# A change to a kernel

A Trainium2 kernel in raw Bass. Each change is traced through the code before it is run; then its result is given, and at the end why.

## The inputs

From the reference program:

~~~python
kernel_name = 'mk_hybrid_d1_jaxref_r8_3297d6'
~~~

The reference program's inputs, by name, type and shape:

~~~text
L0_attn_a_x: float32 [8, 256, 128]
L0_attn_a_W_qkv: float32 [384, 128]
L0_attn_a_b_qkv: float32 [384]
L0_attn_a_W_out: float32 [128, 128]
L0_attn_a_b_out: float32 [128]
L0_attn_b_attention_mask: float32 [4, 128]
L0_attn_b_rel_embeddings: float32 [64, 128]
L0_attn_b_Wq: float32 [128, 128]
L0_attn_b_bq: float32 [128]
L0_attn_b_Wk: float32 [128, 128]
L0_attn_b_bk: float32 [128]
L0_attn_b_Wv: float32 [128, 128]
L0_attn_b_bv: float32 [128]
L0_attn_b_Wo: float32 [128, 128]
L0_attn_b_bo: float32 [128]
L0_attn_b_ln_scale: float32 [128]
L0_attn_b_ln_bias: float32 [128]
L0_ffn_W_base: float32 [128, 128]
L0_ffn_b_base: float32 [128]
L0_ffn_Wd1: float32 [8, 128, 32]
L0_ffn_bd1: float32 [8, 32]
L0_ffn_Wd2: float32 [8, 32, 128]
L0_ffn_bd2: float32 [8, 128]
L0_ffn_Wa_down: float32 [8, 128, 64]
L0_ffn_ba_down: float32 [8, 64]
L0_ffn_Wa_up: float32 [8, 64, 128]
L0_ffn_ba_up: float32 [8, 128]
~~~

## The kernel

This version passes the check below. Parts that the changes do not touch are left out, as marked.

~~~python
from contextlib import ExitStack
import numpy as np
import concourse.bass as bass
from concourse import mybir
from concourse.alu_op_type import AluOpType as ALU
F32 = mybir.dt.float32
BF16 = mybir.dt.bfloat16
ACT = mybir.ActivationFunctionType
AX = mybir.AxisListType
P = 128
D = 128
NH = 16
DH = D // NH
SEQ = 256
NB = 2
NT = NB * SEQ // P
TOK = NB * SEQ
HC = 4
NG = NB * 2
NCH = NG * NH // HC
BH = NB * NH
VC = 32
PARTS = 3
KS = PARTS * PARTS * DH
NE, HE, R = 8, 32, 64
SELW = R + D + 1
SPAN, MAX_REL = 32, 64
NIDX = 32
CEN_C, CEN_P = SPAN + SPAN // 2 - 1, SPAN - SPAN // 2 + 1
EPS_LN, EPS_B = 1e-5, 1e-7
SCALE_A = 1.0 / float(np.sqrt(np.float32(DH)))
SCALE_B = 1.0 / float(np.sqrt(np.float32(3 * DH)))
RELW = 2 * SEQ
def relative_buckets():
    rel = np.arange(-(SEQ - 1), SEQ)
    mid = SPAN // 2
    a = np.where((rel < mid) & (rel > -mid), mid - 1, np.abs(rel)).astype(np.float32)
    steps = np.log(a / np.float32(mid)) / np.log(np.float32((MAX_REL - 1) / mid)) * np.float32(mid - 1)
    log_pos = np.ceil(steps.astype(np.float32)) + mid
    return np.where(a <= mid, a, log_pos * np.sign(rel)).astype(np.int32)
def constant_table():
    bucket = dict(zip(range(-(SEQ - 1), SEQ), relative_buckets()))
    order_c = list(range(0, 16)) + list(range(48, 64))
    order_p = list(range(0, 17)) + list(range(49, 64))
    ohc = np.zeros((P, RELW), np.float32)
    ohp = np.zeros((P, RELW), np.float32)
    for r, _ in bucket.items():
        c = int(np.clip(bucket[r] + SPAN, 0, 2 * SPAN - 1))
        p = int(np.clip(-bucket[-r] + SPAN, 0, 2 * SPAN - 1))
        for part in range(PARTS):
            if c != CEN_C:
                ohc[part * NIDX + order_c.index(c), SEQ - 1 - r] = 1.0
            if p != CEN_P:
                ohp[part * NIDX + order_p.index(p), SEQ - 1 + r] = 1.0
    mask = np.zeros((P, NH), np.float32)
    for p in range(P):
        h = p % NH
        mask[p, (h % 4) * 4 + h // 4] = 1.0
    iota = np.broadcast_to(np.arange(NE, dtype=np.float32), (P, NE))
    return np.ascontiguousarray(np.concatenate([np.eye(P, dtype=np.float32), mask, iota, ohc, ohp], axis=1))
C_ID, C_MASK = 0, P
C_IOTA = C_MASK + NH
CW = C_IOTA + NE
class Signal:
    def __init__(self, sem, keys, step=1):
        self.sem, self.step = sem, step
        self.place = {k: n + 1 for n, k in enumerate(keys)}
        assert len(self.place) == len(keys)
    def at(self, key):
        return self.place[key] * self.step
PAIRS = 8 // NB
CHUNKS = [(L, p, i) for L in "ab" for p in range(PAIRS) for i in range(NCH)]
NUMBER = {c: g for g, c in enumerate(CHUNKS)}
POS = 8
DJ = 8
def group(n):
    L, p, i = CHUNKS[HC * n]
    m = i // HC
    return (L, p, m // 2, m % 2) if L == "a" else (L, p, m % 2, m // 2)
def front_steps(L, p):
    slots = [[("norm1", L, p)], [], [("norm2", L, p)], [("xt", L, p)], [],
             [("q", L, p)], [("k", L, p)]]
    if L == "b":
        for n in range(POS + 1):
            slots.append(([("att", p, n)] if n < POS else []) + ([("att_late", p, n - 1)] if n else []))
    return slots + [[("split1", L, p)], [("v", L, p)], [("split2", L, p), ("load_qk", L, p)]]
def ffn_steps(s, p):
    slots = [[("norm1", s, p)], [], [("norm2", s, p)], [("xt", s, p)], [], [("h", s, p, 0)], [("h", s, p, 1)], []]
    slots += [[("rec", s, p, e)] + ([("square", s, p, e - 1)] if e else []) for e in range(NE)]
    slots += [[("square", s, p, NE - 1)], [("loss", s, p)]] + [[("pick", s, p, n)] for n in range(4)]
    slots += [[("act", s, p)], [], [("ffo", s, p)]]
    if s == "g":
        slots.append([("store", p)])
    return slots
def inner_steps(p):
    return [[("norm1", "n", p)], [], [("norm2", "n", p), ("inner", p)], []]
BANK_JOBS = ("xt", "q", "k", "att", "v", "h", "rec", "loss", "act", "ffo", "OB", "OT", "OP")
JOB_GAP, ATT_GAP = 1, 2
def make_plan():
    last = PAIRS - 1
    assert PAIRS == 4
    sides = {
        ("a", 0): [(0, front_steps("a", 1))],
        ("a", 1): [(0, front_steps("a", 2)), (20, ffn_steps("f", 0))],
        ("a", 2): [(0, front_steps("a", 3))],
        ("a", 3): [(0, front_steps("b", 0)), (0, ffn_steps("f", 1))],
        ("b", 0): [(6, front_steps("b", 1)), (0, ffn_steps("f", 2))],
        ("b", 1): [(22, inner_steps(0)), (0, front_steps("b", 2)), (0, ffn_steps("f", 3))],
        ("b", 2): [(22, inner_steps(1)), (0, front_steps("b", 3)), (0, ffn_steps("g", 0))],
        ("b", 3): [(22, inner_steps(2)), (0, ffn_steps("g", 1)), (0, ffn_steps("g", 2))],
    }
    plan = [s for slot in front_steps("a", 0) for s in slot] + [("v_copy", "a", 0)]
    due = []
    done = set()
    count = start = last_job = 0
    side = []
    def emit(steps, side):
        nonlocal count, due, last_job
        plan.extend(steps)
        count += 1
        steps_due = [s for when, s in sorted(d for d in due if d[0] <= count)]
        plan.extend(steps_due)
        due = [d for d in due if d[0] > count]
        for s in steps:
            if s[0] == "PV" and s[3] % HC == HC - 1:
                n = NUMBER[s[1:]] // HC
                plan.append(("OM", n))
                due += [(count + 3, ("OB", n)), (count + 6, ("OT", n)), (count + 9, ("OP", n))]
        for step in steps_due:
            if step[0] in BANK_JOBS:
                last_job = count
        if side:
            jobs = [s[0] for s in side[0][1] if s[0] in BANK_JOBS]
            gap = ATT_GAP if jobs == ["att"] else JOB_GAP
            if count - start >= side[0][0] and (not jobs or count - last_job >= gap):
                plan.extend(side.pop(0)[1])
                if jobs:
                    last_job = count
    def weigh(g):
        if g < 0 or g in done:
            return []
        done.add(g)
        nxt = [("v_copy",) + CHUNKS[g + 1][:2]] if g % NCH == NCH - 1 and g + 1 < len(CHUNKS) else []
        return [("PV",) + CHUNKS[g]] + nxt
    turned = set()
    def turn(g):
        if g < 0 or g in turned:
            return []
        turned.add(g)
        return [("T",) + CHUNKS[g]]
    for L in "ab":
        for p in range(PAIRS):
            start = count
            side = [(0, slot) for _, slot in side]
            side += [(first, slot) for first, slots in sides[L, p] for slot in slots]
            for i in range(NCH):
                g = NUMBER[L, p, i]
                if L == "b" and i % (NCH // 2) == 0:
                    jobs = [(p, i * 2 // NCH, c, j) for c in "cp" for j in range(DJ)]
                    for m, key in enumerate(jobs):
                        emit([("D",) + key], side)
                        if m == 1:
                            emit(turn(g - 1), side)
                        if m == 3:
                            emit(weigh(g - 2), side)
                        if m == 6:
                            emit(weigh(g - 1), side)
                emit([("S", L, p, i)], side)
                for steps in (turn(g - 1), weigh(g - 2)):
                    if steps:
                        emit(steps, side)
    emit(turn(len(CHUNKS) - 1), side)
    emit(weigh(len(CHUNKS) - 2), side)
    emit(weigh(len(CHUNKS) - 1), side)
    while due:
        emit([], side)
    for _, slot in side:
        plan.extend(slot)
    for slot in inner_steps(last) + ffn_steps("g", last):
        plan.extend(slot)
    return plan
def build(nc, t):
    with ExitStack() as ctx:
        def sb(name, shape, dt=F32):
            return ctx.enter_context(nc.sbuf_tensor(name, shape, dt))
        def sem(name):
            return ctx.enter_context(nc.semaphore(name))
        cst = sb("cst", [P, CW])
        ident = cst[:, C_ID:C_ID + P]
        iota = cst[:, C_IOTA:C_IOTA + NE]
        oh_c = sb("oh_c", [P, RELW], BF16)
        oh_p = sb("oh_p", [P, RELW], BF16)
        ones = sb("ones", [P, P])
        neg_half = sb("neg_half", [P, NT])
        wq, wk, wv, wo = ({L: sb(f"{n}_{L}", [P, D]) for L in "ab"} for n in ("wq", "wk", "wv", "wo"))
        bq, bk = ({L: sb(f"{n}_{L}", [P, 1]) for L in "ab"} for n in ("bq", "bk"))
        bv, bo = ({L: sb(f"{n}_{L}", [P, D]) for L in "ab"} for n in ("bv", "bo"))
        centre = sb("centre", [P, 2])
        ln_s, ln_b = sb("ln_s", [P, D]), sb("ln_b", [P, D])
        pos_w = {y: sb(f"pos_w_{y}", [P, 4, NIDX, 4]) for y in "cp"}
        w_base = sb("w_base", [P, D])
        wd1 = sb("wd1", [P, NE, HE])
        bd1 = sb("bd1", [P, 2])
        wd2 = sb("wd2", [P, NE, D])
        bd2 = sb("bd2", [P, NE])
        w_all = sb("w_all", [P, NE, SELW])
        x = sb("x", [P, PAIRS, NT, D])
        xn = sb("xn", [P, 2, NT, D])
        xnT = sb("xnT", [P, TOK])
        stats = sb("stats", [P, NT, 6])
        mv = sb("mv", [P, NT, 2])
        ve = sb("ve", [P, NT])
        rstd = sb("rstd", [P, NT])
        parts = sb("parts", [P, PARTS * 2 * TOK], BF16)
        qk_parts = parts[:].rearrange("p (s n t) -> p s n t", s=PARTS, n=2)
        att_parts = parts[:].rearrange("p (n s g t) -> p n s g t", n=2, s=PARTS, g=2)
        v = sb("v", [P, NT, NH, VC])
        stack_0 = sb("stack_0", [KS, 2, NB, NH, SEQ], BF16)
        prob = sb("prob", [P, 2, HC, SEQ])
        probT = sb("probT", [P, 2, HC, 2, P])
        qk = sb("qk", [P, 2, TOK])
        rest = sb("rest", [P, 2, TOK])
        pos_rest = rest[:].rearrange("p n (g t) -> p n g t", g=2)
        hT, diff = qk, rest
        nmax = sb("nmax", [P, 2, HC])
        nbias = sb("nbias", [P, 2, HC])
        rsum = sb("rsum", [P, 2, NH])
        rinv = sb("rinv", [P, 2, NH])
        o_sb = sb("o_sb", [P, NH, DH])
        oT = sb("oT", [P, P])
        o_turned = sb("o_turned", [P, HC, P])
        plain = sb("plain", [P, 2, TOK])
        new_v = plain[:, 0, :].rearrange("p (t h d) -> p t h d", t=NT, h=NH)
        ffn_xn = plain[:, 1, :].rearrange("p (t n) -> p t n", t=NT)
        att = {y: sb(f"att_{y}", [PARTS * NIDX, NB, NH, SEQ], BF16) for y in "cp"}
        c2p = sb("c2p", [P, 2, BH, P])
        p2c = sb("p2c", [P, BH, SEQ])
        stack_1 = c2p[:].rearrange("p a b c -> p (a b c)").bitcast(BF16).rearrange(
            "p (n b h t) -> p n b h t", n=2, b=NB, h=NH)[0:KS]
        stacks = [stack_0[:], stack_1]
        tables = c2p[:].rearrange("p a b c -> p (a b c)")[:, 0:2 * RELW]
        aT = sb("aT", [R + 1, TOK])
        w_sel = sb("w_sel", [P, NB, SELW])
        loss_p = sb("loss_p", [P, NB, NE])
        lmin, lkey, kmin, onehot = (sb(n, s) for n, s in (
            ("lmin", [P, NB]), ("lkey", [P, NB, NE]), ("kmin", [P, NB]), ("onehot", [P, NB, NE])))
        spare = p2c[:].rearrange("p a b -> p (a b)")
        rel_sb = spare[0:2 * SPAN, 0:D]
        relT = spare[:, D:D + 2 * SPAN]
        posT = spare[:, 2 * D:2 * D + 2 * SPAN]
        dpos = {c: spare[:, (3 + k) * D:(3 + k) * D + NIDX] for k, c in enumerate("cp")}
        rows = {n: spare[:, (5 + k) * D:(6 + k) * D] for k, n in enumerate(("q", "k", "v", "o"))}
        raw = {n: spare[:, (9 + k) * D:(10 + k) * D] for k, n in enumerate("qk")}
        ps_s = [ctx.enter_context(nc.psum_tensor(f"ps_s{n}", [P, 512], F32)) for n in range(3)]
        ps_t = [ctx.enter_context(nc.psum_tensor(f"ps_t{n}", [P, 512], F32)) for n in range(2)]
        ps_o = ctx.enter_context(nc.psum_tensor("ps_o", [P, 512], F32))
        ps_m = [ctx.enter_context(nc.psum_tensor(f"ps_m{n}", [P, 512], F32)) for n in range(2)]
        q_dram = nc.dram_tensor("q_scratch", (NB, PARTS, PARTS, P, SEQ), BF16, kind="Internal").ap()
        k_dram = nc.dram_tensor("k_scratch", (NB, PARTS, P, SEQ), BF16, kind="Internal").ap()
        att_dram = nc.dram_tensor("att_scratch", (2, NB, PARTS, P, 4 * SEQ), BF16, kind="Internal").ap()
# ... lines 261 to 267 left out
        def column(name):
            return t[name].rearrange("(h d u) -> d h u", d=DH, u=1)
        def everywhere(name):
            return t[name].rearrange("(u n) -> u n", u=1).to_broadcast([P, D])
# ... lines 272 to 287 left out
        loads_zeroed = [
# ... lines 289 to 292 left out
            (aT[R:R + 1, 0:D], t["L0_ffn_b_base"].rearrange("(u n) -> u n", u=1)),
        ] + [(wd2[HE * (e % 4):HE * (e % 4 + 1), e, :], t["L0_ffn_Wd2"][e]) for e in range(NE)]
        ctx.enter_context(nc.allow_non_contiguous_dma(reason="bias vectors laid out one element per partition"))
        with nc.Block() as block:
# ... lines 297 to 315 left out
            def _(pool):
# ... lines 317 to 323 left out
                nc.gpsimd.tensor_tensor(
                    w_all[R:R + 1, :, R:R + D], w_all[R:R + 1, :, R:R + D],
                    aT[R:R + 1, 0:D].rearrange("u (e n) -> u e n", e=1).to_broadcast([1, NE, D]),
                    ALU.add).then_inc(s_bb, 1)
                pool.wait_ge(s_bb, 1)
# ... lines 329 to 331 left out
            def _(pe):
                pe.wait_ge(s_cst, 32)
                pe.wait_ge(s_rows, 16 * 4)
                for k, n in enumerate("qkvo"):
                    ins = nc.tensor.transpose(ps_m[0][:, k * P:(k + 1) * P], rows[n], ident)
                ins.then_inc(s_tr, 1)
                pe.wait_ge(s_load, 16 * len(loads))
                nc.tensor.transpose(ps_o[:, 0:2 * SPAN], rel_sb, ident[0:2 * SPAN, 0:2 * SPAN]).then_inc(s_tr, 1)
                pe.wait_ge(s_trc, 5)
                pe.wait_ge(s_perm, 2)
                nc.tensor.matmul(ps_t[0][:, 0:2 * SPAN], wk["b"][:], relT, start=True, stop=True).then_inc(s_tr, 1)
# ... lines 343 to 375 left out
        def order(*kinds):
            return [s[1:] for s in plan if s[0] in kinds]
        def signal(name, keys, step=1):
            return Signal(sem(name), list(keys), step)
        s_jobs = [s + (half,) for s in plan if s[0] in ("S", "D") for half in range(2)]
        score_keys = [s[1:] for s in s_jobs if s[0] == "S"]
        m_jobs = [s for s in plan if s[0] in ("xt", "q", "k", "att", "v", "h", "rec", "loss", "act", "ffo", "OB", "OT", "OP")
                  and not (s[0] == "att" and s[2] >= POS)]
        s_place = {s: n for n, s in enumerate(s_jobs)}
        m_place = {s: n for n, s in enumerate(m_jobs)}
        fronts = order("q")
        norms, turns = order("norm2"), order("xt")
        ffns = order("loss")
        n_groups = len(CHUNKS) // HC
        parts_stored = {b: signal(f"parts_stored{b}", [k + (n,) for k in fronts for n in range(1 + PARTS)], 16) for b in range(NB)}
# ... lines 391 to 397 left out
        values_weighed = signal("values_weighed", CHUNKS)
        stats_done = signal("stats_done", [k + (n,) for k in order("norm1") for n in range(2 * NT)])
        variance_done = signal("variance_done", order("norm1"))
        root_done = signal("root_done", order("norm1"))
        normed = signal("normed", [k + (n,) for k in norms for n in range(NT)])
        bias_added = signal("bias_added", [s[1:] for s in plan if (s[0] == "xt" and s[1] in "ab") or (s[0] == "norm1" and s[1] == "n")])
        xnT_ready = signal("xnT_ready", turns)
        plain_ready = signal("plain_ready", [(p, n) for L, p in fronts if L == "b" for n in range(2)])
# ... lines 406 to 421 left out
        def t_engine(chunk, hh):
            if hh == 0:
                return "dve"
            return "act" if chunk[0] == "b" or chunk[2] % 2 == 0 else "dve"
# ... lines 426 to 433 left out
        diff_ready = signal("diff_ready", order("rec"))
        losses_ready = signal("losses_ready", order("square"))
        choice_step = signal("choice_step", [k + (n,) for k in ffns for n in range(5)])
        expert_added = signal("expert_added", [k + (b, e) for k in ffns for e in range(NE) for b in range(NB)])
        adapter_hidden_ready = signal("adapter_hidden_ready", [k + (b,) for k in ffns for b in range(NB)])
        ffn_added = signal("ffn_added", ffns)
        inner_norm_step = signal("inner_norm_step", [(p, n) for p in range(PAIRS) for n in range(2)])
        def before(keys, key):
            n = keys.index(key)
            return keys[n - 1] if n else None
        last_ffn_before, last_front_before = {}, {}
        seen_ffn = seen_front = None
        for kind, *key in plan:
            if kind == "norm1" and key[0] != "n":
                last_ffn_before[tuple(key)], last_front_before[tuple(key)] = seen_ffn, seen_front
                if key[0] in "fg":
# ... lines 450 to 452 left out
        def last_chunk_of_group(n):
            return CHUNKS[HC * n + HC - 1]
        def take_s(pe, job):
            n = s_place[job]
            if n >= 3:
                kind, *key = s_jobs[n - 3]
                key = tuple(key)
                if kind == "S":
                    read_out = probs_ready if key[0] == "a" else scores_summed
                else:
                    read_out, key = (spread_by_act if key[4] else spread_by_dve), key[:4]
                pe.wait_ge(read_out.sem, read_out.at(key))
            return ps_s[n % 3]
        def score_bank(job):
            return ps_s[s_place[job] % 3]
        def small_bank(*job):
            return ps_m[m_place[job] % 2]
        def take_m(pe, job):
            n = m_place[job]
            if n >= 2:
                kind, *key = m_jobs[n - 2]
                key = tuple(key)
                if kind in ("q", "k"):
                    read_out = qk_ready_a if key[0] == "a" else plain_ready
                    key = (key[1], "qk".index(kind))
                elif kind == "loss":
                    read_out, key = choice_step, key + (1,)
                elif kind == "act":
# ... lines 481 to 484 left out
                else:
                    read_out = {"xt": xnT_ready, "att": pos_rest_ready, "v": new_v_ready, "h": hidden_ready,
                                "rec": diff_ready, "ffo": ffn_added}[kind]
                pe.wait_ge(read_out.sem, read_out.at(key))
            return ps_m[n % 2]
        def spread_views(k, half):
            p, qt, c, j = k
            src = score_bank(("D",) + k + (half,))[:].rearrange("p (n b) -> p b n", b=BH)
            first = j * 32 + half * 16
            if c == "c":
                return c2p[:, j // 4, :, first % P:first % P + 16], src
            return p2c[:, :, first:first + 16], src
        def stack(L, p):
            return stacks[p % 2 if L == "a" else 0]
        def last_reader_of_stack(L, p):
            if L == "a":
                return ("a", p - 2, NCH - 1) if p >= 2 else None
            return ("b", p - 1, NCH - 1) if p else ("a", PAIRS - 2 + PAIRS % 2, NCH - 1)
# ... lines 503 to 508 left out
        with nc.Block() as block:
            @block.sync
            def _(sp):
                def store_qk(L, p, b):
                    sp.wait_ge(part3_ready.sem, part3_ready.at((L, p, b)))
                    sp.wait_ge(part2_ready.sem, part2_ready.at((L, p, b)))
                    if before(fronts, (L, p)):
                        sp.wait_ge(stack_loaded[b].sem, stack_loaded[b].at(before(fronts, (L, p)) + (PARTS,)))
                    parts_of = [qk_parts[:, :, n, b * SEQ:(b + 1) * SEQ] for n in range(2)]
                    sp.dma_start(k_dram[b].rearrange("j p t -> p j t"), parts_of[1]).then_inc(parts_stored[b].sem, 16)
                    for j in range(PARTS):
                        sp.dma_start(q_dram[b, :, j].rearrange("i p t -> p i t"), parts_of[0]).then_inc(parts_stored[b].sem, 16)
                def load_qk(L, p, b):
                    q_stack, k_stack = (stack(L, p)[:, n] for n in range(2))
                    sp.wait_ge(parts_stored[b].sem, parts_stored[b].at((L, p, PARTS)))
                    if b == 0 and last_reader_of_stack(L, p):
                        sp.wait_ge(score_bank_filled.sem, score_bank_filled.at(("S",) + last_reader_of_stack(L, p) + (1,)))
                    for i in range(PARTS):
                        sp.dma_start(
                            k_stack[i * PARTS * DH:(i + 1) * PARTS * DH, b].rearrange("r h t -> r (h t)"),
                            k_dram[b].rearrange("j (d h) t -> (j d) (h t)", d=DH)).then_inc(stack_loaded[b].sem, 16)
                    sp.dma_start(
                        q_stack[:, b].rearrange("r h t -> r (h t)"),
                        q_dram[b].rearrange("i j (d h) t -> (i j d) (h t)", d=DH)).then_inc(stack_loaded[b].sem, 16)
                def store_positions(p, n):
                    c, b, half = n // 4, n // 2 % 2, n % 2
                    sp.wait_ge(pos_part3_ready.sem, pos_part3_ready.at((p, n)))
                    sp.wait_ge(pos_part2_ready.sem, pos_part2_ready.at((p, n)))
                    if p and n == 0:
                        sp.wait_ge(pos_stack_loaded["c"].sem, pos_stack_loaded["c"].at((p - 1, NB - 1)))
                        sp.wait_ge(pos_stack_loaded["p"].sem, pos_stack_loaded["p"].at((p - 1, NB - 1)))
                    sp.dma_start(att_dram[c, b].rearrange("s p t -> p s t")[:, :, half * 2 * SEQ:(half + 1) * 2 * SEQ],
                                 att_parts[:, n % 2].rearrange("p s g t -> p s (g t)")).then_inc(
                                     pos_parts_stored[n % 2].sem, 16)
                def load_positions(p):
                    if p:
                        sp.wait_ge(score_bank_filled.sem, score_bank_filled.at(("D", p - 1, 1, "p", DJ - 1, 1)))
                    for c in "cp":
                        for b in range(NB):
                            n = 4 * "cp".index(c) + 2 * b
                            for half in range(2):
                                sp.wait_ge(pos_parts_stored[half].sem, pos_parts_stored[half].at((p, n + half)))
                            sp.dma_start(att[c][:, b].rearrange("r h t -> r (h t)"),
                                         att_dram["cp".index(c), b].rearrange("s (i a) t -> (s i) (a t)", a=4)).then_inc(
                                             pos_stack_loaded[c].sem, 16)
                for kind, *key in plan:
                    if kind == "att_late":
                        store_positions(*key)
                    elif kind == "split2":
                        for b in range(NB):
                            store_qk(*key, b)
                        if key[0] == "b":
                            load_positions(key[1])
                    elif kind == "load_qk":
                        for b in range(NB):
                            load_qk(*key, b)
                    elif kind == "store":
                        (p,) = key
# ... lines 567 to 570 left out
            def _(pe):
                def turn_xn(s, p):
                    src = ffn_xn if s in "fg" else xn[:, p % 2]
                    pe.wait_ge(normed.sem, normed.at((s, p, NT - 1)))
                    bank = take_m(pe, ("xt", s, p))
                    for k in range(NT):
                        ins = nc.tensor.transpose(bank[:, k * P:(k + 1) * P], src[:, k, :], ident)
                    ins.then_inc(small_bank_filled.sem, 1)
                def project(which, L, p):
                    pe.wait_ge(xnT_ready.sem, xnT_ready.at((L, p)))
                    bank = take_m(pe, (which, L, p))
                    w = wq[L] if which == "q" else wk[L]
                    nc.tensor.matmul(bank[:], w[:], xnT[:], start=True, stop=True).then_inc(small_bank_filled.sem, 1)
                def project_v(L, p):
                    bank = take_m(pe, ("v", L, p))
                    for k in range(NT):
                        ins = nc.tensor.matmul(bank[:, k * P:(k + 1) * P], xnT[:, k * P:(k + 1) * P],
                                               wv[L][:], start=True, stop=True)
                    ins.then_inc(small_bank_filled.sem, 1)
                def position_terms(p, n):
                    c, b, half = n // 4, n // 2 % 2, n % 2
                    pe.wait_ge(plain_ready.sem, plain_ready.at((p, c)))
                    bank = take_m(pe, ("att", p, n))
                    for g in range(2):
                        ins = nc.tensor.matmul(bank[:, g * SEQ:(g + 1) * SEQ],
                                               pos_w["cp"[c]][:, 2 * half + g].rearrange("p i h -> p (i h)"),
                                               plain[:, c, b * SEQ:(b + 1) * SEQ], start=True, stop=True)
                    ins.then_inc(small_bank_filled.sem, 1)
# ... lines 599 to 670 left out
                def turn_back(n):
                    pe.wait_ge(out_moved.sem, out_moved.at(n))
                    bank = take_m(pe, ("OB", n))
                    for c in range(HC):
                        ins = nc.tensor.transpose(bank[:, c * P:(c + 1) * P], o_turned[:, c, :], ident)
                    ins.then_inc(small_bank_filled.sem, 1)
                def turn_out(n):
                    pe.wait_ge(heads_out_ready.sem, heads_out_ready.at(n))
                    bank = take_m(pe, ("OT", n))
                    nc.tensor.transpose(bank[:, 0:P], o_sb[:].rearrange("p h d -> p (h d)"),
                                        ident).then_inc(small_bank_filled.sem, 1)
                def project_out(n):
                    pe.wait_ge(outT_ready.sem, outT_ready.at(n))
                    bank = take_m(pe, ("OP", n))
                    nc.tensor.matmul(bank[:, 0:P], oT[:], wo[group(n)[0]][:], start=True, stop=True).then_inc(small_bank_filled.sem, 1)
                def hidden(s, p, j):
                    pe.wait_ge(xnT_ready.sem, xnT_ready.at((s, p)))
                    bank = take_m(pe, ("h", s, p, j))
                    nc.tensor.matmul(bank[:], wd1[:, 4 * j:4 * j + 4, :].rearrange("p e h -> p (e h)"),
                                     xnT[:], start=True, stop=True).then_inc(small_bank_filled.sem, 1)
                def reconstruct(s, p, e):
                    pe.wait_ge(hidden_ready.sem, hidden_ready.at((s, p, e // 4)))
                    bank = take_m(pe, ("rec", s, p, e))
                    nc.tensor.matmul(bank[:], wd2[:, e, :], hT[:, e // 4, :],
                                     start=True, stop=True).then_inc(small_bank_filled.sem, 1)
                def sum_losses(s, p):
                    pe.wait_ge(losses_ready.sem, losses_ready.at((s, p, NE - 1)))
                    bank = take_m(pe, ("loss", s, p))
                    nc.tensor.matmul(bank[:, 0:NB * NE], ones[:], loss_p[:].rearrange("p b e -> p (b e)"),
                                     start=True, stop=True).then_inc(small_bank_filled.sem, 1)
                def adapter_down(s, p):
                    bank = take_m(pe, ("act", s, p))
                    for b in range(NB):
                        pe.wait_ge(expert_added.sem, expert_added.at((s, p, b, NE - 1)))
                        ins = nc.tensor.matmul(bank[0:R, b * SEQ:(b + 1) * SEQ], w_sel[:, b, 0:R],
                                               xnT[:, b * SEQ:(b + 1) * SEQ], start=True, stop=True)
                    ins.then_inc(small_bank_filled.sem, 1)
                def ffn_out(s, p):
                    bank = take_m(pe, ("ffo", s, p))
                    pe.wait_ge(adapter_hidden_ready.sem, adapter_hidden_ready.at((s, p, NB - 1)))
                    for k in range(NT):
                        nc.tensor.matmul(bank[:, k * P:(k + 1) * P], xnT[:, k * P:(k + 1) * P], w_base[:],
                                         start=True, stop=False)
                        ins = nc.tensor.matmul(bank[:, k * P:(k + 1) * P], aT[:, k * P:(k + 1) * P],
                                               w_sel[0:R + 1, k // 2, R:R + D], start=False, stop=True)
                    ins.then_inc(small_bank_filled.sem, 1)
                do = {"S": scores, "T": turn_probs, "PV": weigh_values, "D": spread_positions, "OB": turn_back,
                      "OT": turn_out, "OP": project_out, "xt": turn_xn, "v": project_v, "h": hidden,
                      "rec": reconstruct, "loss": sum_losses, "act": adapter_down, "ffo": ffn_out}
                for kind, *key in plan:
                    if kind in ("q", "k"):
# ... lines 722 to 728 left out
            def _(act):
                def copy_xt(s, p):
                    bank = small_bank("xt", s, p)
                    act.wait_ge(small_bank_filled.sem, small_bank_filled.at(("xt", s, p)))
                    last = before(turns, (s, p))
                    if last:
                        job = ("v",) + last if last[0] in "ab" else ("ffo",) + last
                        act.wait_ge(small_bank_filled.sem, small_bank_filled.at(job))
                    nc.scalar.copy(xnT[:], bank[:]).then_inc(xnT_ready.sem, 1)
                def copy_qk(which, L, p):
# ... lines 739 to 742 left out
                    if L == "a":
                        if last:
                            act.wait_ge(rest_ready.sem, rest_ready.at(last + (NB - 1,)))
                        if last_ffn_before[L, p]:
                            act.wait_ge(small_bank_filled.sem, small_bank_filled.at(("rec",) + last_ffn_before[L, p] + (NE - 1,)))
                        nc.scalar.activation(qk[:, n, :], bank[:], ACT.Identity,
                                             bias=(bq, bk)[n]["a"][:]).then_inc(qk_ready_a.sem, 1)
                    else:
                        if n == 0:
                            act.wait_ge(v_ready.sem, v_ready.at(last))
                        elif last_ffn_before[L, p]:
                            act.wait_ge(small_bank_filled.sem, small_bank_filled.at(("xt",) + last_ffn_before[L, p]))
                        nc.scalar.activation(plain[:, n, :], bank[:], ACT.Identity,
                                             bias=(bq, bk)[n]["b"][:]).then_inc(plain_ready.sem, 1)
                def split1(L, p):
                    for b in range(NB):
                        cols = slice(b * SEQ, (b + 1) * SEQ)
                        ready = qk_ready_a if L == "a" else qk_ready_b
                        act.wait_ge(ready.sem, ready.at((p, 1)))
                        if before(fronts, (L, p)):
                            act.wait_ge(parts_stored[b].sem, parts_stored[b].at(before(fronts, (L, p)) + (PARTS,)))
                        if L == "b" and b == 0:
                            for m in range(2):
                                act.wait_ge(pos_parts_stored[m].sem, pos_parts_stored[m].at((p, POS - 2 + m)))
                        nc.scalar.copy(qk_parts[:, 0, :, cols], qk[:, :, cols]).then_inc(part1_ready.sem, 1)
                def split2(L, p):
                    for b in range(NB):
                        cols = slice(b * SEQ, (b + 1) * SEQ)
                        act.wait_ge(rest_ready.sem, rest_ready.at((L, p, b)))
                        nc.scalar.copy(qk_parts[:, 1, :, cols], rest[:, :, cols]).then_inc(part2_ready.sem, 1)
                def position_part1(p, n):
                    bank = small_bank("att", p, n)
                    act.wait_ge(small_bank_filled.sem, small_bank_filled.at(("att", p, n)))
                    if n >= 2:
                        act.wait_ge(pos_parts_stored[n % 2].sem, pos_parts_stored[n % 2].at((p, n - 2)))
                    elif n == 0:
                        for b in range(NB):
                            act.wait_ge(parts_stored[b].sem, parts_stored[b].at(before(fronts, ("b", p)) + (PARTS,)))
                    nc.scalar.copy(att_parts[:, n % 2, 0], bank[:].rearrange("p (g t) -> p g t", g=2)).then_inc(pos_part1_ready.sem, 1)
                def position_part2(p, n):
                    act.wait_ge(pos_rest_ready.sem, pos_rest_ready.at((p, n)))
                    nc.scalar.copy(att_parts[:, n % 2, 1], pos_rest[:, n % 2]).then_inc(pos_part2_ready.sem, 1)
                def spread_out(p, qt, c, j):
                    earlier = chunk_before_half[p, qt] + (1,)
                    act.wait_ge(score_bank_filled.sem, score_bank_filled.at(("S",) + earlier))
                    if earlier[0] == "b":
                        act.wait_ge(scores_summed.sem, scores_summed.at(earlier))
                    act.wait_ge(score_bank_filled.sem, score_bank_filled.at(("D", p, qt, c, j, 1)))
                    nc.scalar.copy(*spread_views((p, qt, c, j), 1)).then_inc(spread_by_act.sem, 1)
# ... lines 792 to 809 left out
                def move_probs(L, p, i):
                    g = NUMBER[L, p, i]
                    for hh in range(2):
                        if t_engine((L, p, i), hh) == "act":
                            act.wait_ge(probs_turned.sem, probs_turned.at((L, p, i, hh)))
                            if g >= 2:
                                act.wait_ge(values_weighed.sem, values_weighed.at(CHUNKS[g - 2]))
                            nc.scalar.copy(probT[:, g % 2, 2 * hh:2 * hh + 2],
                                           ps_t[hh][:].rearrange("p (a b c) -> p a b c", a=2, b=2)).then_inc(moved_by["act"].sem, 1)
                def move_out(n):
                    act.wait_ge(values_weighed.sem, values_weighed.at(last_chunk_of_group(n)))
                    if n:
                        act.wait_ge(small_bank_filled.sem, small_bank_filled.at(("OB", n - 1)))
                    nc.scalar.copy(o_turned[:].rearrange("p c t -> p (c t)"), ps_o[:]).then_inc(out_moved.sem, 1)
                def copy_out(n):
                    bank = small_bank("OT", n)
                    act.wait_ge(small_bank_filled.sem, small_bank_filled.at(("OT", n)))
                    if n:
                        act.wait_ge(small_bank_filled.sem, small_bank_filled.at(("OP", n - 1)))
                    nc.scalar.copy(oT[:], bank[:, 0:P]).then_inc(outT_ready.sem, 1)
                def hidden(s, p, j):
                    bank = small_bank("h", s, p, j)
                    if j == 0:
                        act.wait_ge(rest_ready.sem, rest_ready.at(last_front_before[s, p] + (NB - 1,)))
                        if last_ffn_before[s, p]:
                            act.wait_ge(small_bank_filled.sem, small_bank_filled.at(("rec",) + last_ffn_before[s, p] + (NE - 1,)))
                    act.wait_ge(small_bank_filled.sem, small_bank_filled.at(("h", s, p, j)))
                    nc.scalar.activation(hT[:, j, :], bank[:], ACT.Relu, bias=bd1[:, j:j + 1]).then_inc(hidden_ready.sem, 1)
                def square(s, p, e):
                    act.wait_ge(diff_ready.sem, diff_ready.at((s, p, e)))
                    for b in range(NB):
                        d = diff[:, e % 2, b * SEQ:(b + 1) * SEQ]
                        ins = nc.scalar.activation(d, d, ACT.Square, bias=bd2[:, e:e + 1],
                                                   accum_out=loss_p[:, b, e:e + 1])
                    ins.then_inc(losses_ready.sem, 1)
                def adapter_hidden(s, p):
                    bank = small_bank("act", s, p)
                    act.wait_ge(small_bank_filled.sem, small_bank_filled.at(("act", s, p)))
                    for b in range(NB):
                        cols = slice(b * SEQ, (b + 1) * SEQ)
                        nc.scalar.activation(aT[0:R, cols], bank[0:R, cols], ACT.Relu,
                                             bias=w_sel[0:R, b, R + D:SELW]).then_inc(adapter_hidden_ready.sem, 1)
                do = {"S": exps, "T": move_probs, "OM": move_out, "OT": copy_out, "D": spread_out, "xt": copy_xt,
                      "split1": split1, "split2": split2, "att_late": position_part2, "h": hidden,
                      "square": square, "act": adapter_hidden}
                for kind, *key in plan:
                    if kind in ("q", "k"):
# ... lines 857 to 863 left out
            def _(dve):
                def norm1(s, p):
                    src = xn[:, p % 2] if s == "n" else x[:, p]
                    if s in "fn":
# ... lines 868 to 881 left out
                    nc.vector.tensor_scalar(ve[:], mv[:, :, 1], EPS_B if s == "n" else EPS_LN, None,
                                            ALU.add).then_inc(variance_done.sem, 1)
                def norm2(s, p):
                    src = xn[:, p % 2] if s == "n" else x[:, p]
                    dst = ffn_xn if s in "fg" else xn[:, p % 2]
                    dve.wait_ge(root_done.sem, root_done.at((s, p)))
                    if s == "a" and p >= 2:
                        dve.wait_ge(small_bank_filled.sem, small_bank_filled.at(("xt", "a", p - 2)))
                    elif s == "b" and p >= 2:
                        dve.wait_ge(inner_norm_step.sem, inner_norm_step.at((p - 2, 1)))
                    elif s == "b":
                        dve.wait_ge(small_bank_filled.sem, small_bank_filled.at(
                            ("xt", "a", PAIRS - 2 + (PAIRS + p) % 2)))
                    elif s in "fg":
                        if last_front_before[s, p][0] == "b":
                            dve.wait_ge(small_bank_filled.sem, small_bank_filled.at(("att", last_front_before[s, p][1], POS - 1)))
                            dve.wait_ge(qk_ready_b.sem, qk_ready_b.at((last_front_before[s, p][1], 1)))
                        if last_ffn_before[s, p]:
                            dve.wait_ge(small_bank_filled.sem, small_bank_filled.at(("xt",) + last_ffn_before[s, p]))
                    for k in range(NT):
                        nc.vector.tensor_scalar(dst[:, k, :], src[:, k, :], mv[:, k, 0:1], rstd[:, k:k + 1],
                                                ALU.subtract, ALU.mult).then_inc(normed.sem, 1)
                def inner(p):
                    y = xn[:, p % 2]
                    dve.wait_ge(normed.sem, normed.at(("n", p, NT - 1)))
                    nc.vector.tensor_tensor(
                        y, y, ln_s[:].rearrange("p (u n) -> p u n", u=1).to_broadcast([P, NT, D]), ALU.mult).then_inc(inner_norm_step.sem, 1)
                    dve.wait_ge(inner_norm_step.sem, inner_norm_step.at((p, 0)))
                    dve.wait_ge(bias_added.sem, bias_added.at(("n", p)))
                    nc.vector.tensor_tensor(x[:, p], x[:, p], y, ALU.add).then_inc(inner_norm_step.sem, 1)
# ... lines 912 to 924 left out
                def position_rest(p, n):
# ... lines 926 to 930 left out
                    elif n == 0:
# ... lines 932 to 934 left out
                        if last_ffn_before["b", p]:
                            dve.wait_ge(losses_ready.sem, losses_ready.at(last_ffn_before["b", p] + (NE - 1,)))
                    nc.vector.tensor_tensor(pos_rest[:, n % 2], bank[:].rearrange("p (g t) -> p g t", g=2),
                                            att_parts[:, n % 2, 0], ALU.subtract).then_inc(pos_rest_ready.sem, 1)
                def spread_out(p, qt, c, j):
                    earlier = chunk_before_half[p, qt] + (1,)
                    dve.wait_ge(score_bank_filled.sem, score_bank_filled.at(("S",) + earlier))
                    if earlier[0] == "b":
                        dve.wait_ge(scores_summed.sem, scores_summed.at(earlier))
                    dve.wait_ge(score_bank_filled.sem, score_bank_filled.at(("D", p, qt, c, j, 0)))
                    nc.vector.tensor_copy(*spread_views((p, qt, c, j), 0)).then_inc(spread_by_dve.sem, 1)
# ... lines 946 to 971 left out
                def move_probs(L, p, i):
                    g = NUMBER[L, p, i]
                    for hh in range(2):
                        if t_engine((L, p, i), hh) == "dve":
                            dve.wait_ge(probs_turned.sem, probs_turned.at((L, p, i, hh)))
                            if g >= 2:
                                dve.wait_ge(values_weighed.sem, values_weighed.at(CHUNKS[g - 2]))
                            nc.vector.tensor_copy(probT[:, g % 2, 2 * hh:2 * hh + 2],
                                                  ps_t[hh][:].rearrange("p (a b c) -> p a b c", a=2, b=2)).then_inc(moved_by["dve"].sem, 1)
                def normalize(n):
                    bank = small_bank("OB", n)
                    dve.wait_ge(probs_ready.sem, probs_ready.at(last_chunk_of_group(n) + (1,)))
                    nc.vector.reciprocal(rinv[:, n % 2, :], rsum[:, n % 2, :]).then_inc(inverse_ready.sem, 1)
                    dve.wait_ge(small_bank_filled.sem, small_bank_filled.at(("OB", n)))
                    dve.wait_ge(inverse_ready.sem, inverse_ready.at(n))
                    if n:
                        dve.wait_ge(small_bank_filled.sem, small_bank_filled.at(("OT", n - 1)))
                    nc.vector.tensor_tensor(
                        o_sb[:], bank[:].rearrange("p (h e) -> p h e", e=VC)[:, :, 0:DH],
                        rinv[:, n % 2, :].rearrange("p (h u) -> p h u", u=1).to_broadcast([P, NH, DH]),
                        ALU.mult).then_inc(heads_out_ready.sem, 1)
                def add_out(n):
                    bank = small_bank("OP", n)
                    L, p, b, qt = group(n)
                    dst = (x[:, p] if L == "a" else xn[:, p % 2])[:, 2 * b + qt, :]
                    dve.wait_ge(bias_added.sem, bias_added.at((L, p)))
                    dve.wait_ge(small_bank_filled.sem, small_bank_filled.at(("OP", n)))
                    nc.vector.tensor_tensor(dst, bank[:, 0:P], dst, ALU.add).then_inc(residual_added.sem, 1)
                def difference(s, p, e):
                    bank = small_bank("rec", s, p, e)
                    dve.wait_ge(small_bank_filled.sem, small_bank_filled.at(("rec", s, p, e)))
                    if e >= 2:
                        dve.wait_ge(losses_ready.sem, losses_ready.at((s, p, e - 2)))
                    elif e == 0:
                        dve.wait_ge(xnT_ready.sem, xnT_ready.at((s, p)))
                        dve.wait_ge(part3_ready.sem, part3_ready.at(last_front_before[s, p] + (NB - 1,)))
                        dve.wait_ge(part2_ready.sem, part2_ready.at(last_front_before[s, p] + (NB - 1,)))
                        if last_ffn_before[s, p]:
                            dve.wait_ge(losses_ready.sem, losses_ready.at(last_ffn_before[s, p] + (NE - 1,)))
                    nc.vector.tensor_tensor(diff[:, e % 2], bank[:], xnT[:], ALU.subtract).then_inc(diff_ready.sem, 1)
                def choose(s, p):
                    bank = small_bank("loss", s, p)
                    loss = bank[:, 0:NB * NE].rearrange("p (b e) -> p b e", b=NB)
                    numbers = iota.rearrange("p (u e) -> p u e", u=1).to_broadcast([P, NB, NE])
                    def wide(a):
                        return a[:].rearrange("p (b u) -> p b u", u=1).to_broadcast([P, NB, NE])
                    dve.wait_ge(small_bank_filled.sem, small_bank_filled.at(("loss", s, p)))
                    nc.vector.tensor_reduce(lmin[:], loss, AX.X, ALU.min).then_inc(choice_step.sem, 1)
                    dve.wait_ge(choice_step.sem, choice_step.at((s, p, 0)))
                    nc.vector.tensor_tensor(lkey[:], loss, wide(lmin), ALU.is_gt).then_inc(choice_step.sem, 1)
                    dve.wait_ge(choice_step.sem, choice_step.at((s, p, 1)))
                    nc.vector.scalar_tensor_tensor(out=lkey[:], in0=lkey[:], scalar=float(NE), in1=numbers,
                                                   op0=ALU.mult, op1=ALU.add).then_inc(choice_step.sem, 1)
                    dve.wait_ge(choice_step.sem, choice_step.at((s, p, 2)))
                    nc.vector.tensor_reduce(kmin[:], lkey[:], AX.X, ALU.min).then_inc(choice_step.sem, 1)
                    dve.wait_ge(choice_step.sem, choice_step.at((s, p, 3)))
                    nc.vector.tensor_tensor(onehot[:], numbers, wide(kmin), ALU.is_equal).then_inc(choice_step.sem, 1)
                def pick(s, p, n):
                    dve.wait_ge(choice_step.sem, choice_step.at((s, p, 4)))
                    if n == 0 and last_ffn_before[s, p]:
                        dve.wait_ge(small_bank_filled.sem, small_bank_filled.at(("ffo",) + last_ffn_before[s, p]))
                        dve.wait_ge(adapter_hidden_ready.sem, adapter_hidden_ready.at(last_ffn_before[s, p] + (NB - 1,)))
                    for e in (2 * n, 2 * n + 1):
# ... lines 1035 to 1043 left out
                def add_ffn(s, p):
                    bank = small_bank("ffo", s, p)
                    dve.wait_ge(small_bank_filled.sem, small_bank_filled.at(("ffo", s, p)))
                    nc.vector.tensor_tensor(
                        x[:, p], x[:, p], bank[:].rearrange("p (t n) -> p t n", t=NT), ALU.add).then_inc(ffn_added.sem, 1)
                do = {"S": maxima, "T": move_probs, "D": spread_out, "OB": normalize, "OP": add_out,
                      "norm1": norm1, "norm2": norm2, "inner": inner, "v": take_v, "rec": difference,
                      "loss": choose, "pick": pick, "ffo": add_ffn}
                for kind, *key in plan:
                    if kind == "att":
# ... lines 1054 to 1058 left out
            def _(pool):
                def root(s, p):
                    if s == "n":
                        pool.wait_ge(normed.sem, normed.at(("b", p, NT - 1)))
                        nc.gpsimd.tensor_tensor(
                            x[:, p], x[:, p], ln_b[:].rearrange("p (u n) -> p u n", u=1).to_broadcast([P, NT, D]),
                            ALU.add).then_inc(bias_added.sem, 1)
                    pool.wait_ge(variance_done.sem, variance_done.at((s, p)))
                    nc.gpsimd.tensor_tensor(rstd[:], ve[:], neg_half[:], ALU.pow).then_inc(root_done.sem, 1)
                def add_bias(s, p):
                    if s in "ab":
                        pool.wait_ge(normed.sem, normed.at((s, p, NT - 1)))
                        pool.wait_ge(small_bank_filled.sem, small_bank_filled.at(("xt", s, p)))
                        dst = x[:, p] if s == "a" else xn[:, p % 2]
                        nc.gpsimd.tensor_tensor(
                            dst, dst, bo[s][:].rearrange("p (u n) -> p u n", u=1).to_broadcast([P, NT, D]),
                            ALU.add).then_inc(bias_added.sem, 1)
                def add_centre(which, L, p):
                    if L == "b":
                        n = "qk".index(which)
                        pool.wait_ge(plain_ready.sem, plain_ready.at((p, n)))
                        pool.wait_ge(part1_ready.sem, part1_ready.at(before(fronts, (L, p)) + (NB - 1,)))
                        pool.wait_ge(rest_ready.sem, rest_ready.at(before(fronts, (L, p)) + (NB - 1,)))
                        if last_ffn_before[L, p]:
                            pool.wait_ge(small_bank_filled.sem, small_bank_filled.at(("rec",) + last_ffn_before[L, p] + (NE - 1,)))
                        nc.gpsimd.tensor_scalar(qk[:, n, :], plain[:, n, :], centre[:, n:n + 1], None,
                                                ALU.add).then_inc(qk_ready_b.sem, 1)
                def take_rests(L, p):
                    for b in range(NB):
                        cols = slice(b * SEQ, (b + 1) * SEQ)
                        pool.wait_ge(part1_ready.sem, part1_ready.at((L, p, b)))
                        if b == 0:
# ... lines 1091 to 1093 left out
                            if last_ffn_before[L, p]:
                                pool.wait_ge(losses_ready.sem, losses_ready.at(last_ffn_before[L, p] + (NE - 1,)))
                            if L == "b":
                                pool.wait_ge(pos_part2_ready.sem, pos_part2_ready.at((p, POS - 1)))
# ... lines 1098 to 1100 left out
                def take_part3(L, p):
                    for b in range(NB):
                        cols = slice(b * SEQ, (b + 1) * SEQ)
                        pool.wait_ge(part2_ready.sem, part2_ready.at((L, p, b)))
                        pool.wait_ge(rest_ready.sem, rest_ready.at((L, p, b)))
                        nc.gpsimd.tensor_tensor(qk_parts[:, 2, :, cols], rest[:, :, cols],
                                                qk_parts[:, 1, :, cols], ALU.subtract).then_inc(part3_ready.sem, 1)
                def position_part3(p, n):
                    pool.wait_ge(pos_part2_ready.sem, pos_part2_ready.at((p, n)))
                    pool.wait_ge(pos_rest_ready.sem, pos_rest_ready.at((p, n)))
                    nc.gpsimd.tensor_tensor(att_parts[:, n % 2, 2], pos_rest[:, n % 2], att_parts[:, n % 2, 1],
                                            ALU.subtract).then_inc(pos_part3_ready.sem, 1)
                def copy_v(L, p):
                    pool.wait_ge(new_v_ready.sem, new_v_ready.at((L, p)))
                    g = NUMBER[L, p, 0]
                    if g:
                        pool.wait_ge(values_weighed.sem, values_weighed.at(CHUNKS[g - 1]))
                    nc.gpsimd.tensor_copy(v[:, :, :, 0:DH], new_v).then_inc(v_ready.sem, 1)
                do = {"norm1": root, "xt": add_bias, "split1": take_rests, "split2": take_part3,
                      "att_late": position_part3, "v_copy": copy_v}
                for kind, *key in plan:
# ... lines 1122 to 1125 left out
def kernel(**inputs):
# ... lines 1127 to 1133 left out
    aps = {n: nc.dram_tensor(n, a.shape, _mybir.dt.from_np(a.dtype), kind="ExternalInput").ap()
           for n, a in arrays.items()}
    aps["out"] = nc.dram_tensor("out", inputs["L0_attn_a_x"].shape, _mybir.dt.float32, kind="ExternalOutput").ap()
# ... lines 1137 to 1139 left out
~~~

## The check

Each version is built for the chip and then run in the instruction-level simulator with its race detector on. The run must end, and the outputs must be finite and agree with the reference within bounds. A version can fail by a data race, a semaphore race, a deadlock, NaN or inf, wrong values, a read of memory that it has not written, or a refusal by the build. The simulator fills memory that was never written with NaN and refuses most reads of bytes that still belong to an earlier tile. The race detector takes semaphore waits and drains, with what follows from them, as order. Queue order serves between TensorE's matmuls and transposes, except in the row-tile case below; on another engine it does not order a compute instruction's write after an earlier compute instruction's read, whatever the distance. It also counts as data races, when nothing orders them, two engines on one PSUM bank and 32-partition quadrant, reads included; two matmuls from different row tiles of one tiling mode into one bank and quadrant; and two Pool instructions in which different Q7 cores both read or both write the same 16 partitions, the cores being counted from each operand's start partition. A wait on an engine's compute instruction covers its earlier compute instructions. Most reads of SBUF or PSUM bytes last written under another tensor's name are refused, padding included.

## Change 1, to the kernel above

~~~diff
--- before.py
+++ after.py
@@ -78,17 +78,20 @@
     m = i // HC
     return (L, p, m // 2, m % 2) if L == "a" else (L, p, m % 2, m // 2)
 def front_steps(L, p):
-    slots = [[("norm1", L, p)], [], [("norm2", L, p)], [("xt", L, p)], [],
-             [("q", L, p)], [("k", L, p)]]
+    slots = [[("norm1", L, p)], [], [("norm2", L, p)], [], [("xt", L, p)], [], [("q", L, p)], [("k", L, p)], []]
     if L == "b":
         for n in range(POS + 1):
             slots.append(([("att", p, n)] if n < POS else []) + ([("att_late", p, n - 1)] if n else []))
-    return slots + [[("split1", L, p)], [("v", L, p)], [("split2", L, p), ("load_qk", L, p)]]
+        slots += [[("v", L, p)], [], []]
+    slots += [[("split1", L, p)], [], []]
+    if L == "a":
+        slots += [[("v", L, p)]]
+    return slots + [[("split2", L, p), ("load_qk", L, p)]]
 def ffn_steps(s, p):
-    slots = [[("norm1", s, p)], [], [("norm2", s, p)], [("xt", s, p)], [], [("h", s, p, 0)], [("h", s, p, 1)], []]
+    slots = [[("norm1", s, p)], [], [], [("norm2", s, p)], [], [("xt", s, p)], [], [("h", s, p, 0)], [("h", s, p, 1)], []]
     slots += [[("rec", s, p, e)] + ([("square", s, p, e - 1)] if e else []) for e in range(NE)]
-    slots += [[("square", s, p, NE - 1)], [("loss", s, p)]] + [[("pick", s, p, n)] for n in range(4)]
-    slots += [[("act", s, p)], [], [("ffo", s, p)]]
+    slots += [[("square", s, p, NE - 1)], [], [("loss", s, p)]] + [[("pick", s, p, n)] for n in range(4)]
+    slots += [[], [], [("act", s, p)], [], [], [("ffo", s, p)]]
     if s == "g":
         slots.append([("store", p)])
     return slots
@@ -101,13 +104,13 @@
     assert PAIRS == 4
     sides = {
         ("a", 0): [(0, front_steps("a", 1))],
-        ("a", 1): [(0, front_steps("a", 2)), (20, ffn_steps("f", 0))],
-        ("a", 2): [(0, front_steps("a", 3))],
-        ("a", 3): [(0, front_steps("b", 0)), (0, ffn_steps("f", 1))],
-        ("b", 0): [(6, front_steps("b", 1)), (0, ffn_steps("f", 2))],
-        ("b", 1): [(22, inner_steps(0)), (0, front_steps("b", 2)), (0, ffn_steps("f", 3))],
-        ("b", 2): [(22, inner_steps(1)), (0, front_steps("b", 3)), (0, ffn_steps("g", 0))],
-        ("b", 3): [(22, inner_steps(2)), (0, ffn_steps("g", 1)), (0, ffn_steps("g", 2))],
+        ("a", 1): [(0, front_steps("a", 2)), (16, ffn_steps("f", 0))],
+        ("a", 2): [(0, front_steps("a", 3)), (0, ffn_steps("f", 1))],
+        ("a", 3): [(0, front_steps("b", 0)), (16, ffn_steps("f", 2))],
+        ("b", 0): [(6, front_steps("b", 1)), (0, ffn_steps("f", 3))],
+        ("b", 1): [(20, inner_steps(0)), (0, front_steps("b", 2)), (0, ffn_steps("g", 0))],
+        ("b", 2): [(20, inner_steps(1)), (0, front_steps("b", 3)), (0, ffn_steps("g", 1))],
+        ("b", 3): [(20, inner_steps(2)), (0, ffn_steps("g", 2))],
     }
     plan = [s for slot in front_steps("a", 0) for s in slot] + [("v_copy", "a", 0)]
     due = []
~~~

### Trace

1. Hunks in order.
 - `front_steps` head: empty slots around `xt` and after `k`. It touches only plan positions.
 - `front_steps` tail: for "b", `v` moves ahead of `split1`; for "a" it stays between `split1` and `split2`. Touches `new_v` (= `plain[:, 0]`), `ps_m` order, `new_v_ready`, `part1_ready`.
 - `ffn_steps`: more empty slots around `norm2`, `xt`, `loss`, `act`, `ffo`. Touches `ps_m` order.
 - `sides`: `f1` moves to a2, `f2` to a3, `f3` to b0, `g0` to b1, `g1` to b2, `g2` alone in b3; starts 20 become 16 and 22 become 20. Touches `last_ffn_before`, `last_front_before`, and when `x`, `rest`/`diff`, `qk`/`hT` and `plain`/`ffn_xn` change user.
 No buffer, shape or instruction is added.

2. Deadlock rule. Every engine walks the one `plan` in order. A compute engine's wait on a step later in the plan can close a cycle; waits on earlier steps alone cannot. So slot counts matter. Phase a0 emits 45 counts: `PV` of chunk g falls at 6+3g. Phases a1 to a3 have 48 counts each (S, T, PV per chunk). Due jobs in their local counts are at 3, 9, 12 and every 12 after; the last `OP` of the previous phase is at 6+9 = 15.

3. Does `f0` at 16 start after the residuals of a0? The last PV of a0 is at local 6, `OP` at 15, and `plan.extend(steps_due)` precedes the side slot. Front a2 takes 1..14 (xt 5, q 7, k 8, split1 10, v 13, split2 14). `f0` norm1 is at 16, after 15. With collisions at 21, 24, 33 and 36: xt 22, h 25 and 26, rec 28..32, 34, 35, 37, loss 40, act 47. The slots `[]` and `ffo` spill into a2.

4. `f1` has start 0 in a2: could it precede `OP` of a1 at 15? The spill uses 1 and 2; front a3 uses 3..17 (q blocked at 9, goes at 10; v 16; split2 17). `f1` norm1 is at 18. The suspicion closes with three counts to spare. `f1` reaches act at 47 and spills `[]`, `ffo`.

5. Does front b0 still finish inside a3? If `split2` slipped past 48, ACT would meet `spread_out` for D before the split that PE's position stack needs, and would hang. Spill 1, 2; norm1 3, norm2 5, xt 7, q 10, k 11, empty 12. With `ATT_GAP` 2 the att steps fall at 14, 17, 19, 23, 26, 29, 31, 35; late 36, v 37, split1 40, split2 with `load_qk` 43. That is five before 48. `f2` norm1 is at 44, past a2's 15.

6. Phase b0 has 80 counts. `weigh(g - 1)` is at 10, so OB 13, OT 16, OP 19; later dues 37, 40, 43, 53, 56, 59, 77, 80. `f2` resumes at xt 1 and ends ffo 28. Front b1: norm1 29, q 35, k 36, att 39, 42, 45, 47, 49, 51, 55, 58, v 60, split1 63, split2 66. It finishes before 80. `f3` norm1 at 67 is past `OP` of a3 at 19. `q` at 35 needs `v_ready.at(last)`, whose `v_copy` is in the plan at 10.

7. Phase b1: `f3` resumes at rec2 and ends ffo 20. `inner_steps(0)` starts at 21, later than OP 19. Front b2: norm2 27 waits `inner_norm_step.at((p - 2, 1))`, issued at 23; split2 at 60. `g0` norm1 at 61 follows inner 0. Phase b2: `g0` ends with store 13; inner 1 may start at 20, one after OP 19, where OP's `add_out` precedes it on VectorE. Front b3 then starts at 24, near b2's 25, and fits 80. `g1`, inner 2, `g2` are a single ordered list, and the tail runs inner 3 and `g3` after `while due`. No wait reaches forward on a compute engine.

8. SP does wait forward: `load_qk` for b1 needs S (b,0,15), later than count 66. Does anything before that S need SP again? Counts 67..80 hold `f3` only, with no store or att_late. In b1 the next SP use after 60 is g0's store in b2. The front for b3 likewise precedes only `g1`, whose store cannot be required by PE. No cycle.

9. The `v` move: `take_v` writes `plain[:, 0]` with split1 now behind it. Readers are the att matmuls n = 0..3 and Pool's `add_centre` on q. PE issues `v` after all att, and the Trainium skill's PSUM page states that MATMULs complete in program order, so the bank's fill covers the matmul reads. The body of `take_v` is left out, so its own waits are not relied on.

10. What orders `add_centre`, then? Pool runs both `add_centre` steps before `position_part3(p, 0)`. SP stores after `pos_part3_ready`; ACT's `position_part1(p, 2)` waits `pos_parts_stored` for n-2. PE's take of the bank two jobs after an att waits `pos_rest_ready`, and position_rest subtracts `att_parts[:, n % 2, 0]`, the product of that ACT copy; its own wait line is left out. Apart from that unseen line, the chain reaches VectorE ahead of `v` without split1, which has no VectorE handler. The move removes no ordering visible here.

11. Does anything consume `v` too early? `v_copy` for (b,p) stays with the last PV of the preceding phase, after `v` in all plans (37 in a3 against 10 in b0). `copy_qk` for the next b front waits `v_ready.at(last)` before touching `plain[:, 0]`. `copy_xt` waits `("v",) + last`; `v` earlier only satisfies it sooner. Closed.

12. Changed neighbours of `ffn_xn` = `plain[:, 1]`. Each b front is followed next by an ffn: b0 f2, b1 f3, b2 g0, b3 g1. `norm2` waits att POS-1 and `qk_ready_b` of the last front; the next `copy_qk` k waits `("xt",) + last_ffn_before`. For `f1` the last front is a3, which never writes `plain[:, 1]`, and the `xt` wait on f0 covers the previous ffn. Closed.

13. `hT`/`qk` and `diff`/`rest`. `hidden` waits `rest_ready` of the last front and the last `rec`; `difference` waits `part3_ready`, `part2_ready`. Toward the next front, `copy_qk` a and `add_centre` wait rec NE-1, and `position_rest` and `take_rests` wait losses NE-1. For front b0 these name f1, earlier in the plan (rec7 at a2's 37). Lines filling the two dictionaries are partly left out, but their use is by plan order at `norm1`, and fronts and ffns never interleave, since `side` is one list popped from the front.

14. Buffers `x` and `ps_m`. `f(p)` ends before front b(p): f0 in a2 against b0 in a3, f1 at a3 2 against 29 in b0, f2 at 28 against 25 in b1, f3 at 20 against 24 in b2. Pool's `ln_b` add waits `normed` of (b,p). `take_m` looks up job n-2 from the same plan; each read-out sits at its own step, so it stays behind. Signals are keyed in plan order, and each remains single-engine.

15. Weighing. The riskiest new point is front b0 ending at 43 of 48 in a3, closed by the count in step 5; next the inner start at 20 against OP 19, closed by the count in step 7. The early `v` write depends partly on hidden `take_v` and `position_rest`, but the printed lines give no fault. The forecast is a pass.

Verdict before the run: it passes the check (chance of passing: 87 in 100).

### Result

The version passed the check.

## Why change 1 passed

A near version deadlocked:

~~~text
DeadlockException: Deadlock detected!
simulate(): machine quiescent with 11 timeline(s) still parked — deadlock:
  Core 0: DVE waits for an instruction of its own.
  Core 0: DVE is stuck at I-13364 (EventSemaphore, just before kernel.py:877): residual_added (Sem156) is 7 and must be >= 8. DVE I-13401 (TensorTensor, kernel.py:999) would add 1, but comes 24 instructions after this wait, on the same engine; 24 more instructions would add to it.
[cut]
~~~

From that version to this one (the hunks that bear on the fault; one other is left out):

~~~diff
--- before.py
+++ after.py
@@ -79,15 +79,18 @@
     return (L, p, m // 2, m % 2) if L == "a" else (L, p, m % 2, m // 2)
 def front_steps(L, p):
-    slots = [[("norm1", L, p)], [], [("norm2", L, p)], [("xt", L, p)], [],
-             [("q", L, p)], [("k", L, p)]]
+    slots = [[("norm1", L, p)], [], [("norm2", L, p)], [], [("xt", L, p)], [], [("q", L, p)], [("k", L, p)], []]
     if L == "b":
         for n in range(POS + 1):
             slots.append(([("att", p, n)] if n < POS else []) + ([("att_late", p, n - 1)] if n else []))
-    return slots + [[("split1", L, p)], [("v", L, p)], [("split2", L, p), ("load_qk", L, p)]]
+        slots += [[("v", L, p)], [], []]
+    slots += [[("split1", L, p)], [], []]
+    if L == "a":
+        slots += [[("v", L, p)]]
+    return slots + [[("split2", L, p), ("load_qk", L, p)]]
 def ffn_steps(s, p):
-    slots = [[("norm1", s, p)], [], [("norm2", s, p)], [("xt", s, p)], [], [("h", s, p, 0)], [("h", s, p, 1)], []]
+    slots = [[("norm1", s, p)], [], [], [("norm2", s, p)], [], [("xt", s, p)], [], [("h", s, p, 0)], [("h", s, p, 1)], []]
     slots += [[("rec", s, p, e)] + ([("square", s, p, e - 1)] if e else []) for e in range(NE)]
-    slots += [[("square", s, p, NE - 1)], [("loss", s, p)]] + [[("pick", s, p, n)] for n in range(4)]
-    slots += [[("act", s, p)], [], [("ffo", s, p)]]
+    slots += [[("square", s, p, NE - 1)], [], [("loss", s, p)]] + [[("pick", s, p, n)] for n in range(4)]
+    slots += [[], [], [("act", s, p)], [], [], [("ffo", s, p)]]
     if s == "g":
         slots.append([("store", p)])
~~~

The easiest place to break was `("a", 2): [(0, front_steps("a", 3)), (0, ffn_steps("f", 1))]`. `f1` reads `x[:, 1]`, which needs the four groups of phase a1, numbers 4 to 7, so `norm1` needs `residual_added` at 8. The eighth increment is `add_out(7)` on VectorE, and `(count + 9, ("OP", n))` puts it at local count 15 of a2, because the last `PV` of a1 is at 6.

VectorE walks one `plan` in order, so a `norm1` placed earlier waits for an instruction behind it on its own queue. That rule comes from the code, and the message states it: "DVE waits for an instruction of its own", 7 against 8, the add 24 instructions later.

In the near version the a3 front has 10 slots. Its `sides` are not printed. With `f0` starting at 20, its spilled `ffo` takes count 1 and the front 2 to 11; with 16 nothing spills, and the front takes 1 to 11 because `v` is blocked at 9. Either way `norm1` of `f1` lands at 12. With the 14-slot front of this change, spill takes 1 and 2, the front 3 to 17, and `norm1` lands at 18. Even without spill it would reach 15, where `plan.extend(steps_due)` still comes first. The wait line itself is left out; the message gives its value. The kernel before the change was protected by having no `ffn_steps` in a2.

On a chip. No chip run of this version is shown, and a pass in the simulator leaves that open.

The trace in hindsight. The forecast was right, and step 4 decided it: it asked whether `f1` could precede `OP` of a1 at 15 and placed it at 18, the very wait that parked the near version. The recount gives the same 43 for `split2` in a3, 28 and 66 in b0, 20 and 60 in b1, and `OP` at 19 in the b phases. Steps 9 and 10 leaned on the left-out `take_v` and `position_rest`, step 5's hang on the left-out `spread_positions`, and steps 3, 4 and 7 on the left-out wait of `norm1`. The pass settles the doubt about the earlier `v` write for the simulator.

To carry over. When a static plan shared by in-order engines has slots added, removed or moved to another phase, recount the position of each consumer against the delayed step that produces its data, with spill and blocked slots included. Here a wait placed ahead of its own engine's increment is a certain deadlock.
